# A change to a kernel

A Trainium2 kernel in Tile. Each change is traced through the code before it is run; then its result is given, and at the end why.

## The inputs

The reference program's inputs, by name, type and shape:

~~~text
x: float32 [4, 512, 512]
ctx_2048: float32 [4, 64, 512]
itok_Sx4_0_63: int32 [512, 4]
g_xattn: float32 [2]
g_ffn: float32 [2]
L0_xattn_desc_router: float32 [64, 512]
L0_xattn_W_q: float32 [512, 512]
L0_xattn_b_q: float32 [512]
L0_ffn_gate_w: float32 [32, 512]
L0_ffn_bias: float32 [32]
L0_ffn_w_gate: float32 [32, 256, 512]
L0_ffn_w_up: float32 [32, 256, 512]
L0_ffn_w_down: float32 [32, 512, 256]
L0_ffn_sg: float32 [256, 512]
L0_ffn_su: float32 [256, 512]
L0_ffn_sd: float32 [512, 256]
L1_ffn_router_w: float32 [8, 512]
L1_ffn_gate_w: float32 [8, 512, 352]
L1_ffn_up_w: float32 [8, 512, 352]
L1_ffn_down_w: float32 [8, 352, 512]
L1_ffn_s_gate_w: float32 [512, 704]
L1_ffn_s_gate_b: float32 [704]
L1_ffn_s_up_w: float32 [512, 704]
L1_ffn_s_up_b: float32 [704]
L1_ffn_s_down_w: float32 [704, 512]
L1_ffn_s_down_b: float32 [512]
~~~

## The kernel

This version passes the check below. Parts that the changes do not touch are left out, as marked.

~~~python
import math
from contextlib import ExitStack
import concourse.bass as bass
import concourse.tile as tile
from concourse import mybir
from concourse._compat import with_exitstack
from concourse.masks import make_identity
F32 = mybir.dt.float32
I32 = mybir.dt.int32
AF = mybir.ActivationFunctionType
ALU = mybir.AluOpType
AX = mybir.AxisListType
PSUM = bass.MemoryType.PSUM
DRAM = bass.MemoryType.DRAM
P = 128
B, S, D = 4, 512, 512
T = B * S
NT = T // P
TB = S // P
DC = D // P
N = 64
KSET = 4
HEADS = 16
HD = D // HEADS
E0, K0, I0, CAP = 32, 6, 256, 192
SCALE0 = 1.5
# ... lines 27 to 45 stand in the diff
f2 h0 t0 j t0*2 f2 m2 h0 m2 t0*2 m2*3 n1 h1 e0 h1*2 g0*2 h1*3 t1 r0 t1*2 h1*2 e0*2 t1 e0 t1*2 r0 e0 r0 t1*2
# ... lines 47 to 55 stand in the diff
PLACE = {t: (g, j) for g, ts in enumerate(GROUPS) for j, t in enumerate(ts)}
EPS = 1e-5
BIG = 3.0e38
SENT = -3.3e38
HIT = 3.3e38
EXP = [1.000000032258689, 0.4999999419164143, 0.16666430800008777, 0.041668004726484326,
       0.008374195651311374, 0.0013843606757282282]
# ... lines 63 to 73 left out
):
    nc = tc.nc
    V, A, G, PE = nc.vector, nc.scalar, nc.gpsimd, nc.tensor
    const = ctx.enter_context(tc.tile_pool(name="const", bufs=1))
    dram = ctx.enter_context(tc.tile_pool(name="dram", bufs=1, space=DRAM))
    sm = ctx.enter_context(tc.tile_pool(name="sm", bufs=2))
    work = ctx.enter_context(tc.tile_pool(name="work", bufs=2))
# ... lines 81 to 87 stand in the diff
    y4_dram = dram.tile([2 * T, D], F32, name="y4_dram")
    xs = [const.tile([P, D], F32, name=f"x{t}") for t in range(NT)]
    lnT = [const.tile([P, DC, S], F32, name=f"lnT{g}") for g in range(B)]
    descT_sb = const.tile([P, DC, N], F32, name="descT_sb")
    nc.sync.dma_start(out=descT_sb, in_=descT)
    wq_sb = []
    for ec in range(DC):
        wq = work.tile([P, D], F32, name=f"wq{ec}", tag="row", bufs=NROW)
        nc.sync.dma_start(out=wq, in_=w_q[ec * P : (ec + 1) * P, :])
        wq_sb.append(wq)
# ... lines 98 to 109 left out
    for g in range(B):
        if g % 2 == 0:
            for h in range(2):
                nc.sync.dma_start(out=lnT[g + h], in_=xT[g + h])
        for t in GROUPS[g]:
            nc.sync.dma_start(out=xs[t], in_=x[t * P : (t + 1) * P, :])
# ... lines 116 to 128 left out
    G.affine_select(
        out=tri, in_=ones, compare_op=ALU.is_gt, fill=0.0, base=0,
        pattern=[[1, P]], channel_multiplier=-1,
# ... lines 132 to 134 left out
    tokid = const.tile([P, NT], I32, name="tokid")
    G.iota(tokid, pattern=[[P, NT]], base=0, channel_multiplier=1)
    tok1 = const.tile([P, NT], F32, name="tok1")
    G.tensor_scalar(tok1, tokid, 1.0, None, ALU.add)
    scope12 = ExitStack()
    sm12 = scope12.enter_context(tc.tile_pool(name="sm12", bufs=1))
    tri1 = sm12.tile([P, P], F32, name="tri1")
    G.tensor_tensor(tri1, tri, ident, ALU.add)
    ident2 = sm12.tile([P, N], F32, name="ident2")
    G.tensor_tensor(ident2, ident[:, :N], ident[:, N:], ALU.add)
    iota_i = sm12.tile([P, N], I32, name="iota_i")
    G.iota(iota_i, pattern=[[1, N]], base=0, channel_multiplier=0)
    iota_f = sm12.tile([P, N], F32, name="iota_f")
# ... lines 148 to 158 stand in the diff
    G.memset(odd[:, :, 2], 1.0)
    expert_i = sm12.tile([P, NQ, 3], I32, name="expert_i")
    G.iota(expert_i, pattern=[[2, NQ], [0, 3]], base=0, channel_multiplier=0)
    expert = const.tile([P, NQ, 3], F32, name="expert")
    G.tensor_copy(expert, expert_i)
    G.tensor_tensor(expert, expert, odd, ALU.add)
# ... lines 165 to 176 stand in the diff
    flat0 = wall.rearrange("p w n -> p (w n)")
    wbuf0 = [flat0[:, w * W0 : (w + 1) * W0] for w in range(NW0)]
    def rsqrt_near(y, w, a):
        q = w[1]
        V.tensor_scalar(y.bitcast(I32), a.bitcast(I32), -0.5, 1597463007.0, ALU.mult, ALU.add)
        V.tensor_tensor(w[0], y, y, ALU.mult)
        V.tensor_tensor(w[0], w[0], a, ALU.mult)
# ... lines 184 to 195 left out
    def exp_parts(e, c, m, q):
# ... lines 197 to 199 left out
        V.tensor_scalar(m, m, magic, None, ALU.subtract)
# ... lines 201 to 211 left out
    def transposed(dst, src, name, part=slice(0, P)):
# ... lines 213 to 225 left out
    before = ExitStack()
    ENG = mybir.EngineType
    before.enter_context(tc.manual_schedule(engines={ENG.PE, ENG.DVE, ENG.Activation}))
    inv_sqrt_d = 1.0 / math.sqrt(D)
    NP = 2 * TB
    def tiles2(p):
        return [GROUPS[2 * p + a][k] for k in range(B) for a in range(2)]
    zero = work.tile([P, D], F32, name="zero", tag="row", bufs=NROW)
    G.memset(zero, 0.0)
# ... lines 235 to 241 stand in the diff
    itok_f = sm12.tile([P, TB, KSET], F32, name="itok_f")
    V.tensor_copy(itok_f, itok_sb)
    mask, bm = chain[:, 0, :].rearrange("p (g n) -> p g n", n=N), sm12.tile([P, TB, N], F32, name="bm")
    hit = chain[:, 1:5, :].rearrange("p a n -> p (a n)").rearrange("p (k g n) -> p k g n", k=KSET, n=N)
    for k in range(KSET):
        G.tensor_tensor(
            hit[:, k], iota_f[:, None, :].to_broadcast([P, TB, N]),
            itok_f[:, :, k : k + 1].to_broadcast([P, TB, N]), ALU.subtract,
# ... lines 250 to 253 left out
    V.tensor_scalar(bm, mask, 1.0, BIG, ALU.subtract, ALU.mult)
# ... lines 255 to 266 left out
    msum = sm12.tile([P, 1], F32, name="msum")
    mrow = work.tile([P, D], F32, name="mrow", tag="sg")
    A.activation(mrow, pm, AF.Identity, accum_out=msum)
    V.tensor_scalar(msum, msum, -1.0 / D, None, ALU.mult)
    V.tensor_scalar(mrow, mrow, msum, None, ALU.add)
    bq_desc = sm12.tile([1, N], F32, name="bq_desc")
# ... lines 273 to 277 left out
    mT = sm12.tile([P, DC, N], F32, name="mT")
    A.copy(mT, pmt[:, :DC, :])
    V.scalar_tensor_tensor(
        mask, pmt[:, None, DC, :].to_broadcast([P, TB, N]), inv_sqrt_d, mask, ALU.mult, ALU.mult
    )
    V.tensor_tensor(bm, bm, mask, ALU.add)
    s1 = sm12.tile([P, NP, N + 6], F32, name="s1")
    G.memset(s1[:, :, N:], SENT)
    v1, rep1 = [sm12.tile([P, NP, 8], F32, name=n) for n in ("v1", "rep1")]
    G.memset(rep1, SENT)
    PARTS = [[0], [1], [2, 3]]
# ... lines 289 to 291 left out
    def look1(u):
        n = len(tiles1(u))
        s6 = sm12.tile([P, n, 6], F32, name=f"s61_{u}", tag=f"s61_{u}")
        mv = stats1[u] = sm12.tile([P, n, 2], F32, name=f"mv1_{u}", tag=f"mv1_{u}")
        for j, t in enumerate(tiles1(u)):
            V.bn_stats(s6[:, j, :], xs[t])
            V.bn_aggr(mv[:, j, :], s6[:, j, :])
            yield
    def score1(p):
        pss = ps.tile([P, S], F32, name=f"pss{p}", tag="g")
        for c in range(DC):
            for a in range(2):
                PE.matmul(
                    pss[a * N : (a + 1) * N, :], lhsT=mT[:, c, :], rhs=lnT[2 * p + a][:, c, :],
# ... lines 306 to 308 left out
        sT = work.tile([P, S], F32, name=f"sT{p}", tag="sg")
# ... lines 310 to 314 left out
    def pick1(u):
        na = len(PARTS[u])
        n = B * na
        a = sm12.tile([P, 3, n], F32, name=f"a1_{u}", tag="a1", bufs=2)
# ... lines 319 to 324 left out
        p, a0 = divmod(PARTS[u][0], 2)
        V.tensor_tensor(
            sv, scores1[p].rearrange("p k (a n) -> p a k n", n=N)[:, a0 : a0 + na],
            rs.rearrange("p (a k) -> p a k", a=na)[:, :, :, None].to_broadcast([P, na, B, N]), ALU.mult,
        )
        g = PARTS[u][0]
        V.tensor_tensor(sv, sv, bm[:, g : g + na, None, :].to_broadcast([P, na, B, N]), ALU.add)
# ... lines 332 to 334 left out
        V.tensor_tensor(d, v[:, :, 1], v[:, :, 0], ALU.subtract)
# ... lines 336 to 341 left out
        wa = wa1[u] = sm12.tile([P, n, N], F32, name=f"wa{u}", tag=f"wa{n}")
        V.tensor_tensor(wa, s[:, :, :N], v[:, :, 0:1].to_broadcast([P, n, N]), ALU.is_equal)
        V.tensor_tensor(wa, wa, r[:, :, None].to_broadcast([P, n, N]), ALU.max)
# ... lines 345 to 347 left out
    norms2 = [sm12.tile([P, 5, NP], F32, name=f"n2_{p}") for p in range(2)]
    def mix1(u):
        na = len(PARTS[u])
        p, off = divmod(PARTS[u][0], 2)
# ... lines 352 to 357 left out
        wT = work.tile([P, 2, 2, P], F32, name=f"wT{u}", tag="xnT", bufs=3)
        A.copy(wT[:, :na], pw)
        yield
        def sums(kk, a):
            for r in range(2):
# ... lines 363 to 366 left out
                h = slice(r * N, (r + 1) * N)
                PE.matmul(po, lhsT=wT[h, a, kk, :], rhs=ctx_sb[h, kk, :], start=True, stop=True)
                V.scalar_tensor_tensor(
                    xs[t], po, gates1[u][:, j : j + 1], xs[t], ALU.mult, ALU.add, accum_out=a5[:, 4, i : i + 1]
# ... lines 371 to 373 left out
        def squares(i):
            t = tiles2(p)[i]
            sq = work.tile([P, S], F32, name=f"sq{t}", tag="sg")
            A.activation(sq, xs[t], AF.Square, bias=a5[:, 0, i : i + 1], accum_out=a5[:, 1, i : i + 1])
        for h in range(na):
# ... lines 379 to 382 left out
            means(slice(some[0], some[-1] + 1, some[1] - some[0]))
# ... lines 384 to 386 left out
    def cols(t):
        g, j = PLACE[t]
        return lnT[g][:, :, j * P : (j + 1) * P]
    def norm2(p):
        nm, ss, va, nb, _ = [norms2[p][:, j, :] for j in range(5)]
# ... lines 392 to 397 left out
    def rows2_(p):
        rs, nb = norms2[p]
        for j, t in enumerate(tiles2(p)):
            h = hs[t] = work.tile([P, D], F32, name=f"h{t}", tag="row", bufs=NROW)
            if p == 0:
                A.activation(h, xs[t], AF.Identity, bias=nb[:, j : j + 1], scale=rs[:, j : j + 1])
            else:
                V.tensor_scalar(h, xs[t], rs[:, j : j + 1], nb[:, j : j + 1], ALU.mult, ALU.add)
            nc.sync.dma_start(out=h_dram[t * P : (t + 1) * P, :D], in_=h)
            yield
    def turn2(p):
        for t in tiles2(p):
            transposed(cols(t), hs.pop(t), f"pth{t}")
            yield
    lgs = {}
    def logits2(p):
        pl = ps.tile([P, S], F32, name=f"pl{p}", tag="u")
        for c in range(DC):
            for a in range(2):
                PE.matmul(
                    pl[a * E0 : (a + 1) * E0, :], lhsT=gate0_sb[:, c, :], rhs=lnT[2 * p + a][:, c, :],
# ... lines 419 to 421 left out
        lT = work.tile([P, S], F32, name=f"lT{p}", tag="sg")
# ... lines 423 to 426 left out
        lgs[p] = sm12.tile([P, NP * E0], F32, name=f"lg{p}", tag="lg", bufs=2)
        A.copy(lgs[p], plt.rearrange("p k e -> p (k e)"))
        yield
    s2 = sm12.tile([P, NP, E0 + 2], F32, name="s2")
    G.memset(s2[:, :, E0:], SENT)
    v2, rep2 = [sm12.tile([P, NP, 8], F32, name=n) for n in ("v2", "rep2")]
    G.memset(rep2, SENT)
    sel2 = sm12.tile([P, B, TB, E0], F32, name="sel2")
    rows2 = sm12.tile([P, B, TB, E0], F32, name="rows2")
    G.memset(rows2[:, :, 0, :], 0.0)
    def gate2(p):
        lg, (w, u, z, c, m, q, _) = lgs[p], [chain[:, j, :] for j in range(7)]
# ... lines 439 to 458 left out
        V.tensor_tensor(s2[:, :, :E0], sc, bias0_sb[:, None, :].to_broadcast([P, NP, E0]), ALU.add)
        mr = flat[:, 3 * NP * E0 :][:, : NP * (E0 + 2)].rearrange("p (j e) -> p j e", e=E0 + 2)
        top_picks(s2, K0, E0, v2, rep2, mr)
        sel = sel2[:, :, 2 * p : 2 * p + 2, :]
        V.tensor_scalar(
            sel, mr.rearrange("p (k a) e -> p k a e", a=2)[:, :, :, :E0], HIT, None, ALU.is_equal
        )
        if p == 0:
            V.tensor_copy(rows2[:, :, 1, :], sel2[:, :, 0, :])
            V.tensor_tensor(rows2[:, :, 2, :], sel2[:, :, 0, :], sel2[:, :, 1, :], ALU.add)
        else:
            V.tensor_tensor(rows2[:, :, 3, :], rows2[:, :, 2, :], sel2[:, :, 2, :], ALU.add)
        yield
        sc4 = sc.rearrange("p (k a) e -> p k a e", a=2)
        V.tensor_tensor(sc4, sc4, sel, ALU.mult)
        r = sm12.tile([P, NP], F32, name=f"r2_{p}", tag="r2")
        V.tensor_reduce(r, sc, AX.X, ALU.add)
        V.reciprocal(r, r)
        V.tensor_scalar(r, r, SCALE0, gf[:, 0:1], ALU.mult, ALU.mult)
        wts = sm12.tile([P, B, 2, E0], F32, name=f"wts{p}", tag="wts")
        V.tensor_tensor(
            wts.rearrange("p k a e -> p (k a) e"), sc, r[:, :, None].to_broadcast([P, NP, E0]), ALU.mult
# ... lines 481 to 485 left out
    def load_w0(w, wgu_d, wd_d):
        wgu = wbuf0[w % NW0][:, : 2 * DC * I0].rearrange("p (c i) -> p c i", c=DC)
        wd = wbuf0[w % NW0][:, 2 * DC * I0 :].rearrange("p (c d) -> p c d", d=D)
# ... lines 489 to 496 left out
    def shared0(g, wgu, wd, early):
        it = work.tile([P, I0 // P, S], F32, name=f"it0s_{g}", tag="it")
        for ic in range(I0 // P):
            pg = ps.tile([P, S], F32, name=f"pg0s_{g}_{ic}", tag="g")
            pu = ps.tile([P, S], F32, name=f"pu0s_{g}_{ic}", tag="u")
            for i0, p_ in ((0, pg), (I0, pu)):
                for c in range(DC):
                    PE.matmul(
                        p_, lhsT=wgu[:, c, i0 + ic * P : i0 + (ic + 1) * P], rhs=lnT[g][:, c, :],
# ... lines 506 to 508 left out
            sg = work.tile([P, 512], F32, name=f"sg0s_{g}_{ic}", tag="sg")
# ... lines 510 to 518 left out
        for j, t in enumerate(GROUPS[g]):
            po = ps.tile([P, D], F32, name=f"po0s_{t}", tag="o")
            if early:
                PE.matmul(po, lhsT=ident, rhs=xs[t], start=True, stop=False)
# ... lines 523 to 527 left out
            if early:
                A.copy(xs[t], po)
            else:
                V.tensor_tensor(xs[t], po, xs[t], ALU.add)
            yield
    def run(steps):
        for _ in steps:
            pass
    def filler():
        while True:
            pj = ps_t.tile([P, DC, P], F32, name="pj", tag="pt")
            PE.matmul(pj.rearrange("p c t -> p (c t)"), lhsT=ones, rhs=ctx_sb[:, 0, :], start=True, stop=True)
            yield
    def in_steps(order, does):
        does = does | {"j": filler()}
        for what in order.split():
            what, _, n = what.partition("*")
            for _ in range(int(n or 1)):
                next(does[what])
        for what, steps in does.items():
            assert what == "j" or next(steps, None) is None
    upto = sm12.tile([P, B + 1, E0], F32, name="upto")
    G.memset(upto[:, 0, :], 0.0)
    row_sum = sm12.tile([P, B, E0], F32, name="row_sum")
    look2 = const.tile([P, NT2], I32, name="look2")
    tok2 = const.tile([P, NT2], F32, name="tok2")
    slots2 = slot_no.rearrange("p q r -> p (q r)")
    get2 = const.tile([P, NT2], I32, name="get2")
    rows_of = const.tile([P, NT, 8], I32, name="rows_of")
    key2, kept2 = [
# ... lines 558 to 560 left out
    def count2():
        V.tensor_tensor(row_sum, rows2[:, :, 3, :], sel2[:, :, 3, :], ALU.add)
        for k in range(B):
            V.tensor_tensor(upto[:, k + 1, :], upto[:, k, :], row_sum[:, k, :], ALU.add)
        V.tensor_tensor(rows2, rows2, upto[:, :B, None, :].to_broadcast([P, B, TB, E0]), ALU.add)
        yield
        ptot = ps.tile([P, NT, E0], F32, name="ptot", tag="g")
        PE.matmul(ptot[:, : NT - 1, :], lhsT=ones, rhs=prior[:, 1:, :], start=True, stop=True)
        PE.matmul(ptot[:, NT - 1, :], lhsT=ones, rhs=upto[:, B, :], start=True, stop=True)
        yield
        pcnt = ps.tile([P, B, P], F32, name="pcnt", tag="u")
        for k in range(B):
            PE.matmul(pcnt[:, k, :], lhsT=sel2[:, k, :, :], rhs=tri1, start=True, stop=False)
            PE.matmul(pcnt[:, k, :], lhsT=rows2[:, k, :, :], rhs=ones, start=False, stop=True)
        counts = work.tile([P, B, P], F32, name="counts", tag="row", bufs=NROW)
        A.copy(counts, pcnt)
        nc.sync.dma_start(out=cnt_dram[: NT * E0, :].rearrange("(k p) t -> p k t", p=P), in_=counts)
        yield
        ppos = ps.tile([P, NT, E0], F32, name="ppos", tag="o")
        PE.matmul(ppos, lhsT=tri, rhs=sel2.rearrange("p k j e -> p (k j) e"), start=True, stop=False)
        PE.matmul(ppos, lhsT=ones, rhs=prior, start=False, stop=True)
# ... lines 582 to 590 stand in the diff
            V.scalar_tensor_tensor(
                lookf[p_, :, r], in_tile[p_, h, s_::2], float(E0), expert[p_, :, r], ALU.mult, ALU.add
            )
        V.tensor_copy(look2, lookf.rearrange("p q r -> p (q r)"))
        V.scalar_tensor_tensor(
            tok2, lookf.rearrange("p q r -> p (q r)"), float(P // E0), neg4e.rearrange("p q r -> p (q r)"),
# ... lines 597 to 612 stand in the diff
    for p in range(2):
        does |= {f"b{p}": score1(p), f"n{p}": norm2(p), f"h{p}": rows2_(p), f"t{p}": turn2(p), f"g{p}": logits2(p)}
        does |= {f"r{p}": gate2(p), f"e{p}": shared0(p, *ws0, True)}
    for u in range(len(PARTS)):
        does |= {f"c{u}": look1(u), f"f{u}": pick1(u), f"m{u}": mix1(u)}
    in_steps(FIRST_ORDER, does)
    before.close()
# ... lines 620 to 640 left out
    def parts0(i):
        q, r = divmod(i, 3)
        if r == 1:
            return [(slice(0, HC), 2 * q), (slice(HC, P), 2 * q + 1)]
        return [(slice(0, P), 2 * q + r // 2)]
    def weights0(e):
        weights[e] = load_w0(1 + e, wgu0[e], wd0[e])
    FIND = [range(0, 2), range(2, 4)] + [range(i, i + 4) for i in range(4, NT2, 4)]
    found = {}
    def find0(k):
        found[k] = work.tile([P, 4, P], F32, name=f"found{k}", tag="xn")
        for j, i in enumerate(FIND[k]):
            G.indirect_dma_start(
# ... lines 654 to 657 left out
                bounds_check=(NT + 1) * E0 - 1,
# ... lines 659 to 661 left out
    def count0(k):
        c, n, f = slice(FIND[k][0], FIND[k][-1] + 1), len(FIND[k]), found.pop(k)
        V.tensor_tensor(f[:, :n], f[:, :n], slots2[:, c, None].to_broadcast([P, n, P]), ALU.is_le)
        tok = tok2[:, c]
        ct = sm.tile([P, 4], F32, name=f"ct{k}", tag="ct")
        V.tensor_reduce(ct[:, :n], f[:, :n], AX.X, ALU.add)
        V.tensor_tensor(tok, tok, ct[:, :n], ALU.add)
        V.tensor_scalar(get2[:, c], tok, float(T - 1), None, ALU.min)
    def get0(i):
        rows0[i] = work.tile([P, D + E0], F32, name=f"xb{i}", tag="row", bufs=NROW)
        G.indirect_dma_start(
# ... lines 673 to 676 left out
            bounds_check=T - 1,
            oob_is_err=False,
        )
    xbTs = [lnT[q][:, :, : 3 * P] for q in range(2)]
    H0 = P + HC
    def in0(i):
        q, r = divmod(i, 3)
        xb = rows0.pop(i)
        transposed(xbTs[q % 2][:, :, r * P : (r + 1) * P], xb, f"ptb{i}")
        share[i] = sm.tile([P, 1], F32, name=f"share{i}", tag="share", bufs=8)
        for p_, e in parts0(i):
            V.tensor_copy(share[i][p_, :], xb[p_, D + e : D + e + 1])
    def up0(e):
        q, s_ = divmod(e, 2)
        x_ = xbTs[q % 2][:, :, s_ * H0 : (s_ + 1) * H0]
        two = [ps.tile([P, 2, H0], F32, name=f"{n}{e}", tag=n) for n in "gu"]
        for a, p_ in enumerate(two):
            for ic in range(2):
                for c in range(DC):
                    PE.matmul(
                        p_[:, ic, :], lhsT=weights[e][0][:, c, a * I0 + ic * P : a * I0 + (ic + 1) * P],
                        rhs=x_[:, c, :], start=(c == 0), stop=(c == DC - 1),
                    )
        sg = work.tile([P, 2, H0], F32, name=f"sgb{e}", tag="sg")
        A.activation(sg, two[0], AF.Silu)
        its[e] = work.tile([P, 2, H0], F32, name=f"itb{e}", tag="it")
        V.tensor_tensor(its[e], two[1], sg, ALU.mult)
    def down0(i):
        po = ps.tile([P, D], F32, name=f"pob{i}", tag="o")
        for ic in range(I0 // P):
            for p_, e in parts0(i):
                n = p_.stop - p_.start
                at = (P if e % 2 == 0 else 0) if n < P else (0 if e % 2 == 0 else HC)
                PE.matmul(
                    po[p_, :], lhsT=its[e][:, ic, at : at + n], rhs=weights[e][1][:, ic, :],
                    start=(ic == 0), stop=(ic == I0 // P - 1),
                )
        y = work.tile([P, D], F32, name=f"y{i}", tag="row", bufs=NROW)
        V.tensor_scalar(y, po, share.pop(i), None, ALU.mult)
        return y
    def mean3(b):
        pmn = ps.tile([P, D], F32, name=f"pmn{b}", tag="o")
        h = slice(b % 2 * N, (b % 2 + 1) * N)
        PE.matmul(pmn, lhsT=inv_n[h, :], rhs=ctx_sb[h, b // 2, :], start=True, stop=True)
        for t in range(b * TB, (b + 1) * TB):
            n = N if t % TB == TB - 1 else P
            V.scalar_tensor_tensor(xs[t][:n, :], pmn[:n, :], gx[:n, 1:2], xs[t][:n, :], ALU.mult, ALU.add)
# ... lines 724 to 734 left out
    k2 = sm12.tile([P, NT, 8], F32, name="k2")
    for t in range(NT):
        V.max(out=k2[:, t, :], in_=key2[:, t, :])
    V.tensor_scalar(rows_of, k2, -1.0, zrow[:, 0, 0:1], ALU.mult, ALU.add)
    some = [t for t in range(NT) if FETCH[t] < K0]
    over = sm12.tile([P, len(some)], F32, name="over")
    for j, t in enumerate(some):
        V.tensor_scalar(over[:, j : j + 1], k2[:, t, FETCH[t] : FETCH[t] + 1], 0.0, None, ALU.is_gt)
    beyond = const.tile([P, 1], I32, name="beyond")
    mean3(0)
    mean3(1)
    count0(2)
    get0(4)
    get0(5)
# ... lines 749 to 754 stand in the diff
        k = (i + 6) // 4 + 1
        if i % 4 == 2 and k < len(FIND):
            count0(k)
            find = find0(k + 1) if k + 1 < len(FIND) else iter(())
        if i + 6 < NT2:
            get0(i + 6)
        next(find, None)
        y = down0(i)
        e = 2 * q + NW0 - 1 + r
        if r and e < E0:
# ... lines 765 to 771 stand in the diff
            pov = ps.tile([P, len(some)], F32, name="pov", tag="o")
            PE.matmul(pov, lhsT=ones, rhs=over, start=True, stop=True)
            n_over = sm12.tile([P, 1], F32, name="n_over")
            V.tensor_reduce(n_over, pov, AX.X, ALU.add)
            V.tensor_copy(beyond, n_over)
    in0(0)
    in0(1)
# ... lines 779 to 789 stand in the diff
        after0(i)
# ... lines 791 to 805 stand in the diff
    sel4 = [c4.tile([P, T2, E1], F32, name=f"sel4_{i}") for i in range(2)]
    for i in range(2):
        G.memset(s4[i][:, :, E1:], SENT)
        G.memset(rep4[i], SENT)
    prior4 = c4.tile([P, NT + 1, E1], F32, name="prior4")
    G.memset(prior4[:, 0, :], 0.0)
    base_i = c4.tile([P, E1], I32, name="base_i")
    G.iota(base_i, pattern=[[-T, E1]], base=E1 * T, channel_multiplier=0)
    base4 = c4.tile([P, E1], F32, name="base4")
    G.tensor_copy(base4, base_i)
    ent = c4.tile([P, NT, 2, 2], F32, name="ent")
    ent_i = c4.tile([P, NT, 2], I32, name="ent_i")
    for i in range(2):
        for k in range(2):
            g, g2 = TURN[2 * i : 2 * i + 2]
            G.iota(
                ent_i[:, i * T2 : (i + 1) * T2, k].rearrange("p (g j) -> p g j", g=2),
                pattern=[[(g2 - g) * P, 2], [TB * P, TB]], base=1 + k * T + g * P, channel_multiplier=1,
# ... lines 824 to 826 left out
    for h in range(2):
        G.affine_select(
            out=cmask[h * N : (h + 1) * N, :], in_=ones[h * N : (h + 1) * N, :N], compare_op=ALU.is_ge,
            fill=0.0, base=0, pattern=[[-1, N]], channel_multiplier=1,
# ... lines 831 to 839 left out
    G.iota(
        tile_i[:, :NTS].rearrange("p (k w) -> p k w", w=NW), pattern=[[1, NTS // NW], [NTS // NW, NW]],
        base=0, channel_multiplier=0,
    )
    G.iota(tile_i[:, NTS:], pattern=[[1, NT4 - NTS]], base=NTS, channel_multiplier=0)
    stats4 = [c4.tile([P, 3, TB], F32, name=f"st4_{g}") for g in range(B)]
    def look4(t):
        g, j = PLACE[t]
        V.tensor_scalar(stats4[g][:, 1, j : j + 1], stats4[g][:, 0, j : j + 1], -1.0 / D, None, ALU.mult)
        sq = work.tile([P, D], F32, name=f"sq4_{t}", tag="xn")
# ... lines 850 to 880 stand in the diff
        V.tensor_scalar(a[:, 0, :], stats4[g][:, 2, :], 1.0 / D, EPS, ALU.mult, ALU.add)
        rs = rsqrt(a[:, 0, :], TB, f"ln4_{tag}")
        V.tensor_tensor(a[:, 1, :], stats4[g][:, 1, :], rs, ALU.mult)
        return rs, a[:, 1, :]
    rows4n = {}
    def norm4(g):
        rs, nb = scales4(g, f"d{g}")
        for j, t in enumerate(GROUPS[g]):
            yield
            rows4n[t] = work.tile([P, D], F32, name=f"xn4_{t}", tag="row", bufs=NROW)
            A.activation(rows4n[t], xs[t], AF.Identity, bias=nb[:, j : j + 1], scale=rs[:, j : j + 1])
            nc.sync.dma_start(out=h4_dram[t * P : (t + 1) * P, :], in_=rows4n[t])
        yield
    def turn_in4(g):
        for t in GROUPS[g]:
            transposed(cols(t), rows4n.pop(t), f"pt4_{t}")
            yield
    def logits4(g):
        pl = ps.tile([P, S], F32, name=f"pl4_{g}", tag="u")
        for c in range(DC):
            PE.matmul(pl[32 * c : 32 * c + 32, :], lhsT=gate1p[:, c, :], rhs=lnT[g][:, c, :], start=True, stop=True)
        lT = work.tile([P, S], F32, name=f"lT4_{g}", tag="xn")
# ... lines 903 to 907 left out
        def take():
            i, h = divmod(TURN.index(g), 2)
            h = slice(h * TB, (h + 1) * TB)
            s, v8, rep, mr, sel = [v[i][:, h] for v in (s4, v84, rep4, mr4, sel4)]
# ... lines 912 to 917 left out
            V.tensor_scalar(sel, mr[:, :, :E1], HIT, None, ALU.is_equal)
            n = TURN.index(g) * TB
            for j in range(TB):
                V.tensor_tensor(prior4[:, n + j + 1, :], prior4[:, n + j, :], sel[:, j, :], ALU.add)
# ... lines 922 to 927 left out
    def route4(i):
        pos = places4(i)
        yield
        s, v8, sel = s4[i], v84[i], sel4[i]
        key = sm4.tile([P, T2, E1], F32, name=f"key4_{i}", tag="key4", bufs=1)
        V.scalar_tensor_tensor(
            key, pos, -1.0, base4[:, None, :].to_broadcast([P, T2, E1]), ALU.mult, ALU.add
        )
        V.tensor_tensor(key, key, sel, ALU.mult)
        k8 = sm4.tile([P, T2, 8], F32, name=f"k84_{i}", tag="k84", bufs=1)
# ... lines 938 to 940 left out
        V.tensor_scalar(slot, k8[:, :, 0:2], -1.0, float(E1 * T), ALU.mult, ALU.add)
        yield
        p = sm4.tile([P, T2, E1], F32, name=f"p4_{i}", tag="p4", bufs=1)
        a = sm4.tile([P, T2, E1], F32, name=f"a4_{i}", tag="a4", bufs=1)
        V.tensor_tensor(a, s[:, :, :E1], v8[:, :, 0:1].to_broadcast([P, T2, E1]), ALU.subtract)
        exp_neg(p.rearrange("p t e -> p (t e)"), a.rearrange("p t e -> p (t e)"), T2 * E1, "d")
        yield
        V.tensor_tensor(p, p, sel, ALU.mult)
        r = sm4.tile([P, T2], F32, name=f"r4_{i}", tag="r4")
        V.tensor_reduce(r, p, AX.X, ALU.add)
        V.reciprocal(r, r)
        V.tensor_scalar(r, r, gf[:, 1:2], None, ALU.mult)
        V.tensor_tensor(p, p, r[:, :, None].to_broadcast([P, T2, E1]), ALU.mult)
        yield
        for k in range(2):
            V.tensor_tensor(a, key, k8[:, :, k : k + 1].to_broadcast([P, T2, E1]), ALU.is_equal)
            V.tensor_tensor(a, a, p, ALU.mult)
            V.tensor_reduce(ent[:, i * T2 : (i + 1) * T2, k, 1], a, AX.X, ALU.add)
        yield
        for n in range(T2):
            for k in range(2):
                d = G.indirect_dma_start(
# ... lines 963 to 966 left out
                    bounds_check=E1 * T - 1,
                    oob_is_err=False,
                )
                tc.declare_no_dep(d.ins, group="slot4", reason="slots are distinct")
                tc.add_to_no_dep_group("slot4", d.ins)
            if n % 2:
                yield
    gb_sb = c4.tile([P, 2, 3], F32, name="gb_sb")
    ub_sb = c4.tile([P, 2, 3], F32, name="ub_sb")
# ... lines 976 to 994 stand in the diff
    inv_sqrt_hd = 1.0 / math.sqrt(HD)
    queries = []
    def query3():
        rs, nb = scales4(B - 1, "q")
        for j, t in enumerate(GROUPS[B - 1]):
            q = work.tile([P, D], F32, name=f"q{t}", tag="row", bufs=NROW)
            A.activation(q, xs[t], AF.Identity, bias=nb[:, j : j + 1], scale=rs[:, j : j + 1])
            queries.append(q)
    def stage3(pair):
        bs = pairs3[pair]
        last = GROUPS[B - 1][2 * pair : 2 * pair + 2]
        qs = queries[2 * pair : 2 * pair + 2]
        qT2 = work.tile([P, 2, DC, N], F32, name=f"qT{pair}", tag="xnT", bufs=3)
        qTs = [qT2[:, j] for j in range(2)]
# ... lines 1009 to 1015 stand in the diff
        kbs, vbs = zip(*[kv3[b] for b in bs])
        for half in range(2):
            pq = ps.tile([P, 8, N], F32, name=f"pq{pair}_{half}", tag="gu"[half])
            for j, b in enumerate(bs):
                for cc in range(2):
                    c = 2 * half + cc
# ... lines 1022 to 1025 left out
            pqs.append(pq)
        yield
        for half, pq in enumerate(pqs):
            V.scalar_tensor_tensor(
                at[:, 8 * half : 8 * half + 8, :], pq, inv_sqrt_hd,
                cmask[:, None, :].to_broadcast([P, 8, N]), ALU.mult, ALU.mult,
            )
        V.tensor_tensor(at, at, cneg[:, None, :].to_broadcast([P, HEADS, N]), ALU.add)
        mx = sm.tile([P, HEADS], F32, name=f"mx{pair}", tag="mx")
        V.tensor_reduce(mx, at, AX.X, ALU.max)
        V.tensor_tensor(at, at, mx[:, :, None].to_broadcast([P, HEADS, N]), ALU.subtract)
        A.activation(at, at, AF.Exp)
        yield
        V.tensor_reduce(mx, at, AX.X, ALU.add)
        V.reciprocal(mx, mx)
        V.tensor_tensor(at, at, mx[:, :, None].to_broadcast([P, HEADS, N]), ALU.mult)
        yield
        for half in range(2):
            pt = ps_t.tile([P, 4, P], F32, name=f"pta{pair}_{half}", tag="pt")
            for r in range(4):
                h0 = 8 * half + 2 * r
                PE.transpose(pt[:, r, :], at[:, h0 : h0 + 2, :].rearrange("p h k -> p (h k)"), ident)
            A.copy(aT[:, 4 * half : 4 * half + 4, :], pt)
        pas = []
        for j, b in enumerate(bs):
            pa = ps.tile([P, D], F32, name=f"pa{b}", tag="o")
            for r in range(HEADS // 2):
                PE.matmul(
                    pa[N:P, r * 2 * HD : (r + 1) * 2 * HD],
                    lhsT=aT[:, r, j * N : (j + 1) * N], rhs=vbs[j][:, r, :, :], start=True, stop=True,
                )
            pas.append(pa)
        yield
        for t, pa in zip(last, pas):
            g, j = PLACE[t]
            V.scalar_tensor_tensor(
                xs[t][N:, :], pa[N:, :], gx[N:, 1:2], xs[t][N:, :], ALU.mult, ALU.add,
                accum_out=stats4[g][N:, 0, j : j + 1],
            )
            look4(t)
        yield
    def shared4(u, w, g, wd2=None):
        wgu, wd = views_s4(u, w)
        it = work.tile([P, 3, S], F32, name=f"it1_{u}_{g}", tag="it")
        for ic in range(3):
            pg = ps.tile([P, S], F32, name=f"pg1_{u}_{g}_{ic}", tag="g")
            pu = ps.tile([P, S], F32, name=f"pu1_{u}_{g}_{ic}", tag="u")
            parts = [(slice(0, P), slice(0, S))]
            if u == 0 and ic == 2:
                parts = [(slice(h * N, (h + 1) * N), slice(h * S // 2, (h + 1) * S // 2)) for h in range(2)]
            n = S // len(parts)
            i = slice(ic * P, min(ic * P + P, IS[u]))
            for a, p_ in enumerate((pg, pu)):
                for c in range(DC):
                    for m, k in parts:
                        PE.matmul(
                            p_[m, :n], lhsT=wgu[:, a, c, i], rhs=lnT[g][:, c, k], start=(c == 0), stop=(c == DC - 1)
                        )
            yield
            sg = work.tile([P, S], F32, name=f"sg1_{u}_{g}_{ic}", tag="sg")
# ... lines 1086 to 1090 left out
        for j in range(TB // 2):
            two = (j, j + TB // 2)
            pos = [ps.tile([P, D], F32, name=f"po1_{u}_{g}_{k}", tag="o") for k in two]
# ... lines 1094 to 1100 left out
            if u == 0:
                for h, po in enumerate(pos):
                    h = slice(h * N, (h + 1) * N)
                    PE.matmul(po, lhsT=it[h, 2, j * P : (j + 1) * P], rhs=wd[h, 2, :], start=False, stop=True)
            for po, k in zip(pos, two):
                t = GROUPS[g][k]
                V.scalar_tensor_tensor(xs[t], po, gf[:, 1:2], xs[t], ALU.mult, ALU.add)
                if u == 1:
                    nc.sync.dma_start(out=out[t * P : (t + 1) * P, :], in_=xs[t])
                yield
    def gather(out_, src, idx, n):
        G.indirect_dma_start(
# ... lines 1113 to 1116 left out
            bounds_check=n - 1,
# ... lines 1118 to 1127 left out
    def plan4():
        total4 = ps.tile([P, E1], F32, name="total4", tag="o")
        PE.matmul(total4, lhsT=ones, rhs=prior4[:, NT, :], start=True, stop=True)
# ... lines 1131 to 1133 left out
        ntl, first = plan[:, 0, :], plan[:, 1, :]
        V.tensor_scalar(ntl, total4, 1.0 / P, 0.5 - 1.0 / (2 * P), ALU.mult, ALU.add)
        V.tensor_scalar(ntl, ntl, magic, magic, ALU.add, ALU.subtract)
        V.memset(first, 0.0)
        for e in range(1, E1):
            V.tensor_tensor(first[:, e : e + 1], first[:, e - 1 : e], ntl[:, e - 1 : e], ALU.add)
# ... lines 1140 to 1145 left out
        V.tensor_scalar(eid, tile_f, first[:, 1:2], None, ALU.is_ge)
        for e in range(2, E1):
            V.scalar_tensor_tensor(eid, tile_f, first[:, e : e + 1], eid, ALU.is_ge, ALU.add)
        yield
        used_f = c4.tile([P, 1], F32, name="used_f")
        V.tensor_tensor(used_f, first[:, E1 - 1 :], ntl[:, E1 - 1 :], ALU.add)
# ... lines 1152 to 1154 left out
        V.tensor_scalar(eid, eid, float(P), part_f, ALU.mult, ALU.add)
        V.scalar_tensor_tensor(wrow, same, float(4 * E1 * P), eid, ALU.mult, ALU.add)
        yield
        V.tensor_scalar(ntl, ntl, -1.0, float(T // P), ALU.mult, ALU.add)
        column, more = tile_f, c4.tile([P, NT4], F32, name="more")
        for e in range(1, E1):
            V.tensor_scalar(more, tile_c, first[:, e : e + 1], ntl[:, e - 1 : e], ALU.is_ge, ALU.mult)
# ... lines 1162 to 1166 left out
        G.dma_start(out=tab4, in_=slot_dram.rearrange("(c p) k -> c p k", p=P))
# ... lines 1168 to 1174 left out
        V.tensor_scalar(gatf, slots[:, 0, :], 1.0, 1.0, ALU.max, ALU.subtract)
        V.tensor_scalar(putf, gatf, float(T), -float(T), ALU.is_ge, ALU.mult)
        V.tensor_tensor(gat4, gatf, putf, ALU.add)
        yield
        V.tensor_scalar(putf, slots[:, 0, :], 0.0, float(4 * T), ALU.is_equal, ALU.mult)
# ... lines 1180 to 1183 left out
    def logs(g):
        lg = logits4(g)
        next(lg)
        yield
        take = next(lg)
# ... lines 1189 to 1212 left out
    d4 = ctx.enter_context(tc.tile_pool(name="d4", bufs=1))
# ... lines 1214 to 1220 left out
    def rows4(i):
        xrs[i] = work.tile([P, D], F32, name=f"xr{i}", tag="row", bufs=NROW)
        gather(xrs[i], h4_dram, gat4[:, i : i + 1], T)
    def in4(i):
        xrTs[i] = work.tile([P, DC, P], F32, name=f"xrT{i}", tag="xnT", bufs=3)
        x32 = work.tile([P, DC, B4, 32], F32, name=f"x32_{i}", tag="row", bufs=NROW)
        A.copy(x32, xrs.pop(i).rearrange("p (r c d) -> p c r d", r=B4, c=DC))
        transposed(xrTs[i], x32.rearrange("p c r d -> p (c r d)"), f"ptr{i}")
    def pair_rows4(i):
        rp = d4.tile([P, 2, D], F32, name=f"rp{i}", tag="rp", bufs=3)
        for j in range(2):
            gather(rp[:, j, :], h4_dram, gat4[:, i + j : i + j + 1], T)
        q = d4.tile([P, 2, B4, P], F32, name=f"q{i}", tag="q", bufs=2)
# ... lines 1234 to 1240 left out
    def in4_blocks(i):
        xrTs[i] = work.tile([P, DC, P], F32, name=f"xrT{i}", tag="xnT", bufs=3)
        V.transpose(
            out=xrTs[i].rearrange("p c (a t) -> p a c t", a=B4),
            in_=xqs.pop(i).rearrange("p a (c t) -> p a c t", t=32),
        )
    def up4(i):
        (wgu, _), xbT = views4(at4[i]), xrTs.pop(i)
        pg = ps.tile([P, I1], F32, name=f"pgr{i}", tag="g")
        pu = ps.tile([P, I1], F32, name=f"pur{i}", tag="u")
        for a, p_ in enumerate((pg, pu)):
            for c in range(DC):
                PE.matmul(p_, lhsT=xbT[:, c, :], rhs=wgu[:, a, c, :], start=(c == 0), stop=(c == DC - 1))
        sg = work.tile([P, 512], F32, name=f"sgr{i}", tag="sg")
# ... lines 1255 to 1257 left out
    def turn4(i, tag="it"):
        pt = ps_t.tile([P, 3, P], F32, name=f"pti{i}", tag="pt")
        it = work.tile([P, 3, P], F32, name=f"itr{i}", tag=tag)
        sg = sgs.pop(i)
        for ic, (i0, ni) in enumerate(chunks):
# ... lines 1263 to 1266 left out
    def down4(i):
        (_, wd), it = views4(at4[i]), its.pop(i)
        po = ps.tile([P, D], F32, name=f"por{i}", tag="o")
        for ic, (i0, ni) in enumerate(chunks):
            PE.matmul(po, lhsT=it[:ni, ic, :], rhs=wd[:ni, ic, :], start=(ic == 0), stop=(ic == 2))
        yr = work.tile([P, D], F32, name=f"yr{i}", tag="row", bufs=NROW)
        V.tensor_tensor(yr, po, half_db, ALU.add)
        d = G.indirect_dma_start(
# ... lines 1275 to 1278 left out
            bounds_check=2 * T - 1,
# ... lines 1280 to 1283 left out
    after = [shared4(1, W5, g, wd2) for g in range(B)]
# ... lines 1285 to 1314 left out
    for _ in range(3):
# ... lines 1316 to 1327 left out
            yr = work.tile([P, D], F32, name=f"y4_{t}_{k}", tag="row", bufs=NROW)
            nc.sync.dma_start(out=yr, in_=y4_dram[k * T + t * P : k * T + (t + 1) * P, :])
            V.tensor_tensor(xs[t], xs[t], yr, ALU.add)
    for steps in after:
# ... lines 1332 to 1396 left out
def kernel(**inputs):
# ... lines 1398 to 1401 left out
    for name, a in _host_layout(inputs).items():
        arrays[f"in_{name}_dram"] = a
        args.append(
            nc.dram_tensor(f"in_{name}_dram", a.shape, mybir.dt.from_np(a.dtype), kind="ExternalInput").ap()
        )
    args.append(nc.dram_tensor("out_0_dram", (T, D), F32, kind="ExternalOutput").ap())
# ... lines 1408 to 1411 left out
~~~

## The check

Each version is built for the chip and then run in the instruction-level simulator with its race detector on. The run must end, and the outputs must be finite and agree with the reference within bounds. A version can fail by a data race, a semaphore race, a deadlock, NaN or inf, wrong values, a read of memory that it has not written, or a refusal by the build. The simulator fills memory that was never written with NaN and refuses most reads of bytes that still belong to an earlier tile. Tile gives a tile its slot at its first write; tiles of one tag take their slots in the order in which the code first writes them, while other ready work may be reordered; a deadlock over slots is found when the kernel is built. The race detector takes semaphore waits and drains, with what follows from them, as order. Queue order serves between TensorE's matmuls and transposes, except in the row-tile case below; on another engine it does not order a compute instruction's write after an earlier compute instruction's read, whatever the distance. It also counts as data races, when nothing orders them, two engines on one PSUM bank and 32-partition quadrant, reads included; two matmuls from different row tiles of one tiling mode into one bank and quadrant; and two Pool instructions in which different Q7 cores both read or both write the same 16 partitions, the cores being counted from each operand's start partition. A wait on an engine's compute instruction covers its earlier compute instructions. Most reads of SBUF or PSUM bytes last written under another tensor's name are refused, padding included.

## Change 1, to the kernel above

~~~diff
--- before.py
+++ after.py
@@ -27,19 +27,20 @@
 LIMIT0 = 10.0
 HC = CAP - P
 NT2 = 3 * E0 // 2
-NSLOT = E0 * CAP
+YS = 2 * CAP + 1
+NS = E0 // 2 * YS
 E1, I1 = 8, 352
 NT4 = (2 * T + E1 * (P - 1)) // P
 NTS = 2 * T // P + E1 // 2
 NCOL4 = E1 * T // P
-FETCH = [K0] * 9 + [5, 4, 3, 3, 3, 2, 2]
+ALL = 9
+FETCH = [K0] * ALL + [5, 4, 3, 3, 3, 2, 2]
 NROW = 9
 ORDER = """
-e2 k e2 s e2*2 s*4 e2*2 s*4 e3 s k s e3 s e2 s e2 s*4 e3*2 s*2 n2 s*2 e3 s e3 n2*2 t2 s e3 n2*2 s e3 s t2*3 l2
-s*8 d2 s*3 d2 l2*2 q s*2 d2 s d2 a0 s d2*2 s*2 a0 a1 s a0 d2*2 s*4 d2 a0*2 d2 s*2 a0 s k a1 s*7 n0*4 s t0*2 n0
-t0*2 a1 l0 s l0 s*2 d0 l0 s r0 a1 s*3 d0 a1*2 n3 s r0 d0*2 s*2 d0 n3*3 s r0 n3 s d0 r0 s d0 t3 d0 t3 s*5 n1
-t3*2 r0*4 n1 d0 n1*3 l3 t1*4 l3 l1*2 l3 d3 r0 l1 d0 r1 p r1*3 d3*2 r1 d3*3 r1*4 p d3 p*4 w d1 d3 w d1 d3*2
-d1*3 p*2 d1*4 p d1
+e3 k*3 s*9 e3*2 s*7 e3 s*2 e3 s e3 s e3 s e3 s e2 s q s*3 e2 n0 a0 a1 e2 s*6 n0*4 s*3 e2 t0*4 a0 l0 s*3 a0
+e2*2 s*2 e2*2 a1 a0 n1 s*2 a1 l0 d0 n1*4 d0 s*2 l0 a0 t1*4 l1 d0 s*4 a0 a1 s*4 n2 d0 l1 a1 d0 l1 d0 a1 n2*4 d0*2
+n3 d0*2 t2*4 l2 n3*4 d1 r0*2 d1 l2*2 t3*4 l3 d1 r0 l3*2 d1*2 r1 p r0*2 d1 r1 p d1*2 r0*4 r1 d1*2 r1*2 d2 p d2 p*2
+d2 r1*4 d2*3 w*2 p d2*4 d3 p d3 p*2 d3*8
 """
 FIRST_ORDER = """
 c0*4 c1*2 b0*2 f0 c1 f0*2 m0 c1 f1 j m0*2 b1 c2*2 f1 j f1 c2 m1*2 b1 m1 c2 j c2*4 n0 h0 t0 h0*3 f2 h0 t0*2 h0
@@ -47,9 +48,13 @@
 g1*2 e0 r0*2 r1*4 o e1 e0 j e1*2 e0 o*2 e1 j o e1 r1 o e1*3 o*2
 """
 NYK = 7
+AHEAD = [3, 7, 0, 4, 8, 6, 2, 5, 1]
+NAHEAD = 30
+LATE = "3 7 11 11 15 0 0 4 4 4 8 8 3 7 11 15 8 12 12 12 5 5 5 1 1 1 9 9 9 9 9 13 13 13 6 6 2 2 10 10 10 14 2 6 10 14"
 NW = 3
 NW0 = 4
 WROW = 2 * DC * I1
+FROM = 41
 IS = [2 * P + P // 2, 3 * P]
 GROUPS = [[TB * b + g for b in range(B)] for g in range(TB)]
 EARLY = 2
@@ -81,7 +86,7 @@
     ps_t = ctx.enter_context(tc.tile_pool(name="ps_t", bufs=2, space=PSUM))
     ps = ctx.enter_context(tc.tile_pool(name="ps", bufs=2, space=PSUM))
     h_dram = dram.tile([T, D + E0], F32, name="h_dram")
-    y_dram = dram.tile([NSLOT + P, D], F32, name="y_dram")
+    y_dram = dram.tile([NS + P, D], F32, name="y_dram")
     cnt_dram = dram.tile([(NT + 1) * E0, P], F32, name="cnt_dram")
     h4_dram = dram.tile([T, D], F32, name="h4_dram")
     slot_dram = dram.tile([E1 * T, 2], F32, name="slot_dram")
@@ -148,11 +153,11 @@
     G.tensor_copy(iota_f, iota_i)
     NQ = NT2 // 3
     slot_no = const.tile([P, NQ, 3], F32, name="slot_no")
-    for r in range(3):
+    for r, way, first, p_ in ((0, 1, -1, slice(0, P)), (1, 1, P - 1, slice(0, HC)), (1, -1, 2 * P, slice(HC, P)), (2, -1, P, slice(0, P))):
         G.tensor_scalar(
-            slot_no[:, :, r], tok1[:, 0:1].to_broadcast([P, NQ]), -1.0 + (P if r == 1 else 0), None, ALU.add
-        )
-    G.tensor_scalar(slot_no[HC:, :, 1], slot_no[HC:, :, 1], -float(HC), None, ALU.add)
+            slot_no[p_, :, r], tok1[p_, 0:1].to_broadcast([p_.stop - p_.start, NQ]), float(way), float(first),
+            ALU.mult, ALU.add,
+        )
     odd = const.tile([P, NQ, 3], F32, name="odd")
     G.memset(odd, 0.0)
     G.memset(odd[HC:, :, 1], 1.0)
@@ -165,12 +170,12 @@
     neg4e = const.tile([P, NQ, 3], F32, name="neg4e")
     G.tensor_scalar(neg4e, expert, -float(P // E0), None, ALU.mult)
     zrow_i = sm12.tile([P, NQ, 2], I32, name="zrow_i")
-    G.iota(zrow_i, pattern=[[-3 * P, NQ], [-2 * P, 2]], base=NSLOT, channel_multiplier=1)
+    G.iota(zrow_i, pattern=[[-YS, NQ], [-2 * CAP, 2]], base=NS, channel_multiplier=1)
     zrow = sm12.tile([P, NQ, 2], F32, name="zrow")
     G.tensor_copy(zrow, zrow_i)
-    back = sm12.tile([P, NQ, 2], F32, name="back")
-    G.memset(back, 0.0)
-    G.memset(back[:, :, 1], float(CAP))
+    way = sm12.tile([P, NQ, 2], F32, name="way")
+    G.memset(way, -1.0)
+    G.memset(way[:, :, 1], 1.0)
     wall = const.tile([P, NW, WROW + 3 * D], F32, name="wall")
     wbuf = [wall[:, w, :] for w in range(NW)]
     W0 = 2 * DC * I0 + I0 // P * D
@@ -235,7 +240,8 @@
     full = sm12.tile([E0, P], F32, name="full")
     G.memset(full, float(4 * T))
     nc.sync.dma_start(out=cnt_dram[NT * E0 :, :], in_=full)
-    nc.sync.dma_start(out=y_dram[NSLOT:, :], in_=zero)
+    nc.sync.dma_start(out=y_dram[NS:, :], in_=zero)
+    nc.sync.dma_start(out=y_dram[:NS, :].rearrange("(q r) d -> r q d", r=YS)[CAP], in_=zero[:NQ, :])
     nc.sync.dma_start(out=slot_dram.rearrange("(c p) k -> c (p k)", p=P), in_=zero[:, : 2 * P])
     chain = sm12.tile([P, 7, NP * E0], F32, name="chain")
     flat = chain.rearrange("p a n -> p (a n)")
@@ -582,9 +588,14 @@
         yield
         ended = flat[:, : NT * E0]
         in_tile = sm12.tile([P, 2, E0], F32, name="in_tile")
-        for h in range(2):
-            V.tensor_scalar(ended, ptot.rearrange("p t e -> p (t e)"), slot_no[:, 0, h : h + 1], None, ALU.is_le)
-            V.tensor_reduce(in_tile[:, h, :], ended.rearrange("p (t e) -> p e t", e=E0), AX.X, ALU.add)
+        for s_ in range(2):
+            V.tensor_scalar(
+                ended.rearrange("p (t e) -> p t e", e=E0)[:, :, s_::2], ptot[:, :, s_::2],
+                slot_no[:, 0, 2 * s_ : 2 * s_ + 1], None, ALU.is_le,
+            )
+        V.tensor_reduce(in_tile[:, 0, :], ended.rearrange("p (t e) -> p e t", e=E0), AX.X, ALU.add)
+        V.tensor_scalar(ended, ptot.rearrange("p t e -> p (t e)"), slot_no[:, 0, 1:2], None, ALU.is_le)
+        V.tensor_reduce(in_tile[:, 1, :], ended.rearrange("p (t e) -> p e t", e=E0), AX.X, ALU.add)
         yield
         lookf = sm12.tile([P, NQ, 3], F32, name="lookf")
         for r, h, s_, p_ in ((0, 0, 0, slice(0, P)), (2, 0, 1, slice(0, P)), (1, 1, 0, slice(0, HC)), (1, 1, 1, slice(HC, P))):
@@ -597,16 +608,15 @@
             ALU.mult, ALU.add,
         )
         yield
-        back_, zrow_ = [
-            v.rearrange("p q s -> p (q s)")[:, None, :].to_broadcast([P, NT, E0]) for v in (back, zrow)
+        way_, zrow_ = [
+            v.rearrange("p q s -> p (q s)")[:, None, :].to_broadcast([P, NT, E0]) for v in (way, zrow)
         ]
-        V.scalar_tensor_tensor(key2, ppos, float(P), back_, ALU.is_ge, ALU.mult)
-        V.tensor_tensor(key2, key2, ppos, ALU.subtract)
-        V.scalar_tensor_tensor(
-            kept2, ppos, float(CAP), sel2.rearrange("p k j e -> p (k j) e"), ALU.is_lt, ALU.mult
-        )
+        sel = sel2.rearrange("p k j e -> p (k j) e")
+        V.scalar_tensor_tensor(key2, ppos, float(CAP), way_, ALU.min, ALU.mult)
         V.tensor_tensor(key2, key2, zrow_, ALU.add)
-        V.tensor_tensor(key2, key2, kept2, ALU.mult)
+        V.scalar_tensor_tensor(kept2[:, ALL:], ppos[:, ALL:], float(CAP), sel[:, ALL:], ALU.is_lt, ALU.mult)
+        V.tensor_tensor(key2[:, :ALL], key2[:, :ALL], sel[:, :ALL], ALU.mult)
+        V.tensor_tensor(key2[:, ALL:], key2[:, ALL:], kept2[:, ALL:], ALU.mult)
         yield
     ws0 = load_w0(0, wsgu0, wsd0)
     does = {"o": count2()}
@@ -749,6 +759,12 @@
     find = find0(3)
     next(find)
     next(find)
+    def late(i, n):
+        if i >= FROM:
+            for _ in range(n):
+                if len(coming) == NYK - 1:
+                    add4()
+                ask4(i)
     def after0(i):
         nonlocal find, ws0
         q, r = divmod(i, 3)
@@ -765,7 +781,11 @@
             weights0(e)
         elif r and e == E0:
             ws0 = load_w0(1 + E0, wsgu0, wsd0)
-        nc.sync.dma_start(out=y_dram[i * P : (i + 1) * P, :], in_=y)
+        for n in range(0, P, HC if r == 1 else P):
+            at = q * YS + r * P + (n > 0 or r == 2) + n
+            m = HC if r == 1 else P
+            nc.sync.dma_start(out=y_dram[at : at + m, :], in_=y[n : n + m, :])
+        late(i, 3)
         if i in (5, 11):
             mean3(2 + i // 6)
         if i == 17:
@@ -779,11 +799,13 @@
     up0(0)
     in0(2)
     weights0(NW0 - 1)
-    for q in range(E0 // 2):
+    coming = []
+    def pair0(q):
         i = 3 * q
         if q:
             after0(i - 1)
         up0(2 * q + 1)
+        late(i - 1, 2)
         if i + 3 < NT2:
             in0(i + 3)
             in0(i + 4)
@@ -791,15 +813,16 @@
         after0(i + 1)
         if i + 3 < NT2:
             up0(2 * q + 2)
+            late(i + 1, 2)
             in0(i + 5)
-    after0(NT2 - 1)
+    for q in range(FROM // 3):
+        pair0(q)
     scope12.close()
     c4 = ctx.enter_context(tc.tile_pool(name="c4", bufs=1))
     sm4 = ctx.enter_context(tc.tile_pool(name="sm4", bufs=2))
     scope3 = ExitStack()
     between = scope3.enter_context(tc.tile_pool(name="between", bufs=1))
-    TURN = [2, 0, 3, 1]
-    FIRST = [6, 2, 14, 10, 3, 11, 15, 7, 0, 4, 8, 12, 5, 1, 9, 13]
+    TURN = [0, 1, 2, 3]
     T2 = 2 * TB
     s4, mr4 = [[c4.tile([P, T2, E1 + 6], F32, name=f"{n}_{i}") for i in range(2)] for n in ("s4", "mr4")]
     v84, rep4 = [[c4.tile([P, T2, 8], F32, name=f"{n}_{i}") for i in range(2)] for n in ("v84", "rep4")]
@@ -850,31 +873,48 @@
         A.activation(
             sq, xs[t], AF.Square, bias=stats4[g][:, 1, j : j + 1], accum_out=stats4[g][:, 2, j : j + 1]
         )
-    def fetch(t, k):
-        yk = between.tile([P, D], F32, name=f"yk{t}_{k}", tag="yk", bufs=NYK)
+    def fetch(t, k, pool, tag, bufs, rows=NS + P):
+        yk = pool.tile([P, D], F32, name=f"yk{t}_{k}", tag=tag, bufs=bufs)
         G.indirect_dma_start(
             out=yk,
             out_offset=None,
-            in_=y_dram[:, :],
+            in_=y_dram[:rows, :],
             in_offset=bass.IndirectOffsetOnAxis(ap=rows_of[:, t, k : k + 1], axis=0),
-            bounds_check=NSLOT + P - 1,
+            bounds_check=rows - 1,
             oob_is_err=False,
         )
         return yk
+    def open_after(i):
+        q, r = divmod(i, 3)
+        return 2 * (NQ - 1 - q) + (2, 1, 0)[r]
+    ready = [min(i for i in range(NT2) if open_after(i) < K0 - k) for k in range(K0)]
+    todo = [(t, k) for k in range(K0) for t in AHEAD][:NAHEAD]
+    for t in map(int, LATE.split()):
+        todo.append((t, sum(t == t_ for t_, _ in todo)))
+    assert sorted(todo) == [(t, k) for t in range(NT) for k in range(FETCH[t])]
+    def ask4(i):
+        if todo:
+            t, k = todo.pop(0)
+            rows = NS + P
+            if i < NT2 - 1:
+                assert t < ALL and ready[k] <= i
+                q, r = divmod(ready[k], 3)
+                rows = q * YS + (P, 2 * P + 1, YS)[r]
+            coming.append((t, k, fetch(t, k, between, "yk", NYK, rows)))
+    def add4():
+        t, k, yk = coming.pop(0)
+        g, j = PLACE[t]
+        if k < FETCH[t] - 1:
+            V.tensor_tensor(xs[t], xs[t], yk, ALU.add)
+        else:
+            V.scalar_tensor_tensor(
+                xs[t], xs[t], 1.0, yk, ALU.mult, ALU.add, accum_out=stats4[g][:, 0, j : j + 1]
+            )
+            look4(t)
     def sums4():
-        todo = [(t, k) for t in FIRST for k in range(FETCH[t])]
-        coming = [fetch(*todo[n]) for n in range(NYK)]
-        for n, (t, k) in enumerate(todo):
-            g, j = PLACE[t]
-            if k < FETCH[t] - 1:
-                V.tensor_tensor(xs[t], xs[t], coming.pop(0), ALU.add)
-            else:
-                V.scalar_tensor_tensor(
-                    xs[t], xs[t], 1.0, coming.pop(0), ALU.mult, ALU.add, accum_out=stats4[g][:, 0, j : j + 1]
-                )
-                look4(t)
-            if n + NYK < len(todo):
-                coming.append(fetch(*todo[n + NYK]))
+        while coming:
+            add4()
+            ask4(NT2 - 1)
             yield
     def scales4(g, tag):
         a = sm4.tile([P, 2, TB], F32, name=f"va4_{tag}", tag="va4", bufs=3)
@@ -976,19 +1016,28 @@
     nc.sync.dma_start(out=gb_sb, in_=sgb1)
     nc.sync.dma_start(out=ub_sb, in_=sub1)
     def keys3(b):
-        kb = between.tile([P, DC, 4, N], F32, name=f"kb{b}", tag="kb", bufs=2)
-        vb = between.tile([P, HEADS // 2, 2, HD], F32, name=f"vb{b}", tag="vb", bufs=2)
+        if b < 2:
+            kb = between.tile([P, DC, 4, N], F32, name=f"kb{b}", tag="kb", bufs=2)
+            vb = between.tile([P, HEADS // 2, 2, HD], F32, name=f"vb{b}", tag="vb", bufs=2)
+        else:
+            w = wbuf0[0][:, b % 2 * W0 // 2 :][:, : W0 // 2]
+            kb = w[:, : DC * 4 * N].rearrange("p (c h n) -> p c h n", h=4, n=N)
+            vb = w[:, DC * 4 * N :].rearrange("p (g h d) -> p g h d", h=2, d=HD)
         nc.sync.dma_start(out=kb, in_=kblk[b])
         nc.sync.dma_start(out=vb, in_=vblk[b])
         return kb, vb
+    spare = [lnT[3], wbuf0[2][:, : DC * S].rearrange("p (c s) -> p c s", s=S)]
     pairs3 = [(2 * pair, 2 * pair + 1) for pair in range(2)]
     kv3 = {}
+    for q in range(FROM // 3, NQ):
+        pair0(q)
+    after0(NT2 - 1)
     loop.close()
     by_hand.close()
     with tc.If(nc.values_load(beyond[0:1, :], min_val=0, max_val=P * NT) > 0):
         for t in some:
             for k in range(FETCH[t], K0):
-                V.tensor_tensor(xs[t], xs[t], fetch(t, k), ALU.add)
+                V.tensor_tensor(xs[t], xs[t], fetch(t, k, work, "row", NROW), ALU.add)
     by_hand.enter_context(tc.manual_schedule(engines={ENG.PE, ENG.DVE}))
     cneg = c4.tile([P, N], F32, name="cneg")
     V.tensor_scalar(cneg, cmask, 1.0, 10000.0, ALU.subtract, ALU.mult)
@@ -1009,7 +1058,7 @@
         for qT, q, t in zip(qTs, qs, last):
             transposed(qT, q, f"ptq{t}", part=slice(P - N, P))
         yield
-        at_, aT_ = [lnT[1 + 2 * pair][:, c : c + 2, :] for c in (0, 2)]
+        at_, aT_ = [spare[pair][:, c : c + 2, :] for c in (0, 2)]
         at = at_.rearrange("p c (h k) -> p (c h) k", k=N)
         aT = aT_.rearrange("p c (r m) -> p (c r) m", m=P)
         pqs = []
~~~

### Trace

1. Hunks in order.
- Constants: `YS` = 2*192+1 = 385, `NS` = 16*385 = 6160, `ALL`, a new `ORDER`, `AHEAD`, `NAHEAD` = 30, `LATE`, `FROM` = 41.
- `y_dram` becomes `[NS + P, D]`.
- `slot_no` is built by four Pool instructions; `zrow` gets a new pattern; `back` becomes `way`.
- One more zero DMA goes into row `CAP` of each pair block.
- `count2`: `ended` and `in_tile` are computed per parity, `key2` with a min, and `kept2` only for tiles from `ALL` on.
- `after0`: split output DMAs, then `late(i, 3)`. The pair loop becomes `pair0`; pairs 13 to 15 now run after `scope12.close()` and after `c4` and `between` open.
- `TURN` changes and `FIRST` goes. `fetch`, `ask4`, `add4`, `sums4` are rewritten around the lists `todo` and `coming`.
- `keys3` for b >= 2 uses `wbuf0[0]`; `spare` replaces `lnT[1]` for pair 1. The fallback fetch uses tag `row`.

2. Row layout. Even expert: row = NS+p - (NS - 385q + p - min(pos,192)) = 385q + min(pos,192). Odd expert: 385q + 384 - min(pos,192). In the tiles before `ALL`, an overflow lands on 385q+192, the row zeroed by `[CAP], in_=zero[:NQ, :]`. The writes are r=0 at 385q; r=1 at 385q+128 (64 rows) and 385q+193 (64 rows); r=2 at 385q+257. `slot_no` gives p; 128+p; 255-p for p in 64..127; 127-p. Row 193+(p-64) equals 384-(255-p), and 257+p equals 384-(127-p). The layout agrees. The smallest key is 6160-5775-384 = 1, so every kept key stays positive.

3. `in_tile`. Even columns compare with `slot_no[:, 0, 0:1]`, odd ones with `2:3`, and the r=1 half with `1:2`; the `lookf` loop picks the matching parity and partitions. `ended` holds 512 of the 1792 floats of `flat`. These values hold.

4. Does the `slot_no` rewrite race on Pool? The third instruction starts at partition 64 and reads `tok1[64:, 0:1]`, which the first and fourth read from start 0, so different cores read those partitions. Whether anything orders the three is not visible: their outputs are disjoint bytes of one tile. This remains possible, not shown.

5. Early fetches. `open_after` gives `ready` = 40, 42, 43, 45, 46, 47 for k = 0..5. Ask trips: i=41 takes 3+2, 42 takes 3, 43 takes 3+2, 44 takes 3+2, 45, 46 and 47 take 3 each. Entries 0..4 and 5..7 are k=0. At 43, entry 8 is k=0 and 9..12 are k=1 (ready 42). At 44 come 13..17, k=1. At 45 and 46 come 18..23, k=2 (ready 43). The assertion in `ask4` holds. The row limit for k=0 is 13*385+257, past every row closed at trip 40.

6. How many additions are done when the loop ends? `late(i + 1, 2)` stands under `if i + 3 < NT2`, so pair 15 (i=45) skips it; `late(40, ...)` fails `i >= FROM`. Total asks: seven `after0` calls with 3 each = 21, plus three `late(..., 2)` at 41, 43, 44 = 6, making 27. `add4` runs only when `len(coming) == NYK - 1`, which is 6, so additions = 27 - 6 = 21. Six remain in `coming`.

7. What does `sums4` owe? The sum of `FETCH` is 54+5+4+3+3+3+2+2 = 76; `todo` has 30 + 46 = 76. So 76 - 21 = 55 steps are needed. The old `ORDER` has exactly 76 `s` steps for its 76 additions, so one `s` is one addition. The new `ORDER`: line one 9+7+2+1+1+1+1+1+3+6+3+3 = 38; line two 2+2+2+4+4 = 14; none after. That is 52. Three are missing.

8. Does the closing assertion catch it? `next(steps, None) is None`: generators yield None, so one more step runs (53) and the assertion holds. Two entries would stay unadded, the last `10` and `14`. The build is not stopped there.

9. Who reads too early? `q` comes after 9+7+2+1+1+1+1+1 = 23 `s` steps, so after 21+23 = 44 additions, entries 0..43. `LATE` starts at entry 30: entries 42 and 43 are tiles 3 and 7, entry 44 is the last of tile 11, entry 45 the last of tile 15. So `look4(11)` and `look4(15)` have not been traced. `query3` calls `scales4(B - 1, "q")`, which reads `stats4[g][:, 2, :]` for g=3, all four columns; `GROUPS[3]` = 3, 7, 11, 15. Columns 2 and 3 get their value only from `accum_out=stats4[g][:, 2, j : j + 1]` in `look4`. They are unwritten at that read.

10. Is step 9 a miscount? The other readers test it. The first `n0` stands at s=26: 47 additions, while group 0 ends with the third `12`, entry 49, needing 50. The first `n1` stands at s=40: 61, while group 1 ends at entry 63, needing 64. The first `n2` stands at s=52: 73 against 76. Each is short by exactly three. No reordering mends it: a later write cannot feed an earlier read in program order.

11. What do those bytes hold? `stats4` lives in `c4`, opened after `scope12.close()`; whether those bytes were `sm12` bytes or never written is not printed. Either way nothing wrote them as `st4_3` before the read: they hold another tile's data or the NaN fill.

12. Remaining places. `keys3`: 1024 + 512 = 1536 = W0/2 fits. `spare[1]` is 2048 of 3072 elements. When stage 4 weights overwrite `wall` is left out. The `sm12` tiles `over` and `n_over` are used at i=17, before the scope closes.

13. Weighing: the certain fault is `scales4` reading two unwritten columns of `stats4[3]` at `q`, met on every schedule. The Pool reads of step 4 are only possible. The forecast is a read of memory not yet written; a NaN met first is the nearest alternative.

Verdict before the run: it reads memory that it has not written, or goes out of bounds (chance of passing: 6 in 100).

### Result

The version read memory that it had not written, or went out of bounds.

~~~text
RuntimeError: Attempt to read data for sbuf tensor st4_3_2823 (id: 389) accessed memory that's potentially conflicting with
  - chain_206 (line 246, id: 60)
~~~

## Trying a fix

Steps 6 to 9 found this fault: 21 additions in the loop and 23 at `q` leave columns 2 and 3 of `st4_3_2823` unwritten. Its id is 389; the bytes still count as `chain_206`, id 60, created at line 246. Three more `s` before `q` are needed.

~~~diff
--- before.py
+++ after.py
@@ -38,5 +38,5 @@
 NROW = 9
 ORDER = """
-e3 k*3 s*9 e3*2 s*7 e3 s*2 e3 s e3 s e3 s e3 s e2 s q s*3 e2 n0 a0 a1 e2 s*6 n0*4 s*3 e2 t0*4 a0 l0 s*3 a0
+e3 k*3 s*12 e3*2 s*7 e3 s*2 e3 s e3 s e3 s e3 s e2 s q s*3 e2 n0 a0 a1 e2 s*6 n0*4 s*3 e2 t0*4 a0 l0 s*3 a0
 e2*2 s*2 e2*2 a1 a0 n1 s*2 a1 l0 d0 n1*4 d0 s*2 l0 a0 t1*4 l1 d0 s*4 a0 a1 s*4 n2 d0 l1 a1 d0 l1 d0 a1 n2*4 d0*2
 n3 d0*2 t2*4 l2 n3*4 d1 r0*2 d1 l2*2 t3*4 l3 d1 r0 l3*2 d1*2 r1 p r0*2 d1 r1 p d1*2 r0*4 r1 d1*2 r1*2 d2 p d2 p*2
~~~

With `s*12`, `q` comes after 47 additions, so entries 44 and 45 are traced; `n0`, `n1` and `n2` stand at 50, 64 and 76. The total is 21 + 55 = 76. The last four `e3` steps now precede entries 42 to 45, which close tiles 3, 7, 11 and 15, so the row sums include the shared output. No buffer grows. The Pool reads of `tok1` from partition 64 remain the main risk of a hidden second fault. Chance of passing: 85 in 100.

The patched version passed the check.

The run confirms that three more `s` steps before `q` remove the refused read; the patched version was not run on a chip. The try asks for more before `q` than `q` needs: `q` needs 46 additions, so two more `s` would serve it. The third serves `n0`, `n1` and `n2`, and could stand after `q` if it came before `n0`. The patch cures the fault and gives up no part of the change: the loop still asks 27 times, three short of `NAHEAD`. The closing assertion still accepts a yielded None and should be mended. That `e3` steps add tile by tile rests on left-out lines: some of `shared0`, and those that tie `e3` to it. The call that runs `ORDER` is left out too; that it goes through `in_steps` and its closing assertion is inferred.

## Why change 1 failed

A reader gets only what was traced before it, whether or not its engine is scheduled by hand. Before the change `sums4` made all 76 additions itself, one for each `s` of `ORDER`, so the string alone placed every `look4` ahead of its readers.

By the code, a chip would be harmed (not run): queries would be scaled from stale bytes, and two fetched tiles would never be added.

The trace in hindsight. The forecast was right, by steps 6, 7 and 9.

Step 1 is false in "`spare` replaces `lnT[1]` for pair 1": by `lnT[1 + 2 * pair]`, pair 0 used `lnT[1]` and pair 1 used `lnT[3]`. Now pair 0 uses `lnT[3]` and pair 1 uses `wbuf0[2]`.

Step 5 is false in "`ready` = 40, 42, 43, 45, 46, 47": `open_after(41)` is 4, below 5, and `open_after(44)` is 2, below 3, so the list is 40, 41, 43, 44, 46, 47. Its "k=1 (ready 42)" falls with it. The `ask4` assertion still holds.

Step 11 left the old owner open; the message names `chain`. Step 4's Pool doubt concerns lines that the patched version keeps, and the check accepted them there; the chip is not settled. Step 12 rests on left-out lines for `wall`.

To carry over. When work moves from a scheduled step string into an earlier loop, add the loop's completed items to the steps and compare the running total with what each reader needs. Check too that the closing assertion can tell a yielded None from an exhausted generator.
